# A change to a kernel

A Trainium2 kernel in Tile for eight cores. Each change is traced through the code before it is run; then its result is given, and at the end why.

## The inputs

From the reference program:

~~~python
kernel_name = 'mk_adaln_ffn_d1_seqx_r4_30d875'
~~~

The reference program's inputs, by name, type and shape, before any split over the cores:

~~~text
x: bfloat16 [2, 1024, 256]
cond_1024: bfloat16 [2, 256]
L0_cond_weight: bfloat16 [256, 256]
L0_ffn_router_w: bfloat16 [8, 256]
L0_ffn_router_b: bfloat16 [8]
L0_ffn_lang_w: bfloat16 [4, 256]
L0_ffn_lang_b: bfloat16 [4]
L0_ffn_w1: bfloat16 [8, 256, 1024]
L0_ffn_b1: bfloat16 [8, 1024]
L0_ffn_w2: bfloat16 [8, 1024, 256]
L0_ffn_b2: bfloat16 [8, 256]
~~~

## The kernel

This version passes the check below.

~~~python
from concourse import bass, mybir
from concourse.replica_groups import get_cc_xor_peer_info
P = 128
E = 8
J = 6
C = 16 * J
JG = 2
NG = J // JG
CG = 16 * JG
T = 2
D = 256
KD = 2
H = 1024
M = 8
NL = 4
J0 = 4
PARTS = ((1, 4), (4, 8))
PB = (128, 64)
F32 = mybir.dt.float32
BF = mybir.dt.bfloat16
ALU = mybir.AluOpType
ACTF = mybir.ActivationFunctionType
AX = mybir.AxisListType
ET = mybir.EngineType
ALL = ("core_a", "core_b", "hbm")
def input_shard_spec():
    return {
        "x": (None, ALL, None),
        "L0_ffn_w1": (ALL, None, None),
        "L0_ffn_b1": (ALL, None),
        "L0_ffn_w2": (ALL, None, None),
        "L0_ffn_b2": (ALL, None),
    }
def kernel(tc, ins, outs):
    nc = tc.nc
    out = outs[0]
    x = ins["x"]
    cond = ins["cond_1024"]
    W = ins["L0_cond_weight"]
    rw, rb = ins["L0_ffn_router_w"], ins["L0_ffn_router_b"]
    lw, lb = ins["L0_ffn_lang_w"], ins["L0_ffn_lang_b"]
    w1, b1, w2, b2 = ins["L0_ffn_w1"], ins["L0_ffn_b1"], ins["L0_ffn_w2"], ins["L0_ffn_b2"]
    G = [list(range(8))]
    V, A, PE, PL = nc.vector, nc.scalar, nc.tensor, nc.gpsimd
    with tc.sbuf_pool(name="sb", bufs=1) as sb, tc.psum_pool(name="ps", bufs=1) as ps:
        def st(shape, dt, name):
            return sb.tile(shape, dt, name=name)
        def pa(shape, dt):
            return ps.tile(shape, dt, name="pa", tag="pa", bufs=2)
        def pb(shape, dt):
            return ps.tile(shape, dt, name="pb", tag="pb", bufs=5)
        rx = [st([P, E, KD, CG], BF, f"rx{g}") for g in range(NG)]
        ry = [st([P, JG, D], BF, f"ry{g}") for g in range(NG)]
        ev = [st([P, E, D], BF, f"ev{t}") for t in range(T)]
        shared = [t[:] for t in rx + ry + ev]
        with tc.collective(replica_groups=G, shared_outs=shared, sems=2 * NG + 5) as cc, \
                tc.manual_schedule(engines={ET.PE, ET.DVE, ET.Activation, ET.SP, ET.Pool}):
            sx, sy, so = cc.sems[0:NG], cc.sems[NG:2 * NG], (cc.sems[2 * NG:2 * NG + 2], cc.sems[2 * NG + 2:])
            Wn = st([P, KD, D], BF, "Wn")
            nc.sync.dma_start(out=Wn[:], in_=W.rearrange("(k p) o -> p k o", p=P))
            cn = st([T, D], BF, "cn")
            nc.scalar.dma_start(out=cn[:], in_=cond[:, :])
            xn = st([P, T, D], BF, "xn")
            nc.sync.dma_start(out=xn[:], in_=x.rearrange("b p d -> p b d"))
            Rn = st([12, D], BF, "Rn")
            nc.sync.dma_start(out=Rn[4:12, :], in_=rw[:, :])
            nc.sync.dma_start(out=Rn[0:4, :], in_=lw[:, :])
            eps = st([P, 1], F32, "eps")
            V.memset(eps[:], 1e-8)
            warm = st([P, 1], F32, "warm")
            A.activation(out=warm[:], in_=eps[:], func=ACTF.Sqrt)
            ones = st([P, P], BF, "ones")
            V.memset(ones[:], 1.0)
            nines = st([2, P], BF, "nines")
            V.memset(nines[:], 9.0)
            lp = st([P, T, NL + 1], F32, "lp")
            V.memset(lp[:], 0.0)
            ident = st([P, P], BF, "ident")
            V.memset(ident[:], 0.0)
            PL.affine_select(out=ident[:], in_=ident[:], compare_op=ALU.not_equal, fill=1.0, base=0, pattern=[[-1, P]], channel_multiplier=1)
            brow = st([2, 12], BF, "brow")
            V.memset(brow[:], 0.0)
            tie = st([2, E], F32, "tie")
            PL.iota(tie[:], pattern=[[1, E]], base=0, channel_multiplier=0, allow_small_or_imprecise_dtypes=True)
            V.tensor_scalar(out=brow[:, 4:12], in0=tie[:], scalar1=-(2.0 ** -20), scalar2=None, op0=ALU.mult)
            nc.sync.dma_start(out=brow[0:1, 0:4], in_=lb.rearrange("(o n) -> o n", o=1))
            nc.sync.dma_start(out=brow[0:1, 4:12], in_=rb.rearrange("(o n) -> o n", o=1))
            tri = st([P, P], BF, "tri")
            PL.affine_select(out=tri[:], in_=ones[:], compare_op=ALU.is_ge, fill=0.0, base=0, pattern=[[1, P]], channel_multiplier=-1)
            iot = st([P, C], BF, "iot")
            PL.iota(iot[:], pattern=[[1, C]], base=1, channel_multiplier=0, allow_small_or_imprecise_dtypes=True)
            crow = st([1, E, 16], BF, "crow")
            PL.iota(crow[:], pattern=[[0, E], [1, 16]], base=1, channel_multiplier=0, allow_small_or_imprecise_dtypes=True)
            jrow = st([P, J], F32, "jrow")
            PL.iota(jrow[:], pattern=[[16, J]], base=0, channel_multiplier=0, allow_small_or_imprecise_dtypes=True)
            sel = st([2 * E, 2, E, 16], BF, "sel")
            V.memset(sel[:], 0.0)
            for q in range(2):
                PL.affine_select(out=sel[:, q], in_=sel[:, q], compare_op=ALU.not_equal, fill=1.0, base=-E * q, pattern=[[-1, E], [0, 16]], channel_multiplier=1)
            w1s = st([P, KD, H], BF, "w1s")
            nc.sync.dma_start(out=w1s[:], in_=w1[0].rearrange("(k p) h -> p k h", p=P))
            b1n = st([M, P], BF, "b1n")
            nc.sync.dma_start(out=b1n[:], in_=b1[0].rearrange("(m p) -> m p", p=P))
            w2s = st([P, M, D], BF, "w2s")
            nc.sync.dma_start(out=w2s[:], in_=w2[0].rearrange("(m p) d -> p m d", p=P))
            b2s = st([P, D], BF, "b2s")
            nc.sync.dma_start(out=b2s[:], in_=b2.broadcast_to([P, D]))
            fill_ps = ps.tile([P, P], F32, name="fill", tag="fill", bufs=1)
            def filler(n):
                for _ in range(n):
                    PE.matmul(fill_ps[:], lhsT=ones[:], rhs=ones[:], start=True, stop=True)
            filler(18)
            pc = pa([P, KD, T], BF)
            for k in range(KD):
                PE.transpose(pc[:, k, :], cn[:, k * P:(k + 1) * P], ident[0:T, 0:T])
            csq = st([P, KD, T], BF, "csq")
            A.activation(out=csq[:], in_=pc[:], func=ACTF.Square, scale=1.0 / 16)
            W2q = st([P, KD, D], BF, "W2q")
            V.tensor_tensor(out=W2q[:], in0=Wn[:], in1=Wn[:], op=ALU.mult)
            ys = st([P, KD, T], F32, "ys")
            V.tensor_scalar(out=ys[:], in0=pc[:], scalar1=1.0 / 16, scalar2=None, op0=ALU.mult)
            pWT = [pb([P, D], BF) for k in range(KD)]
            def wt(oc, ic):
                PE.transpose(pWT[oc][:, ic * P:(ic + 1) * P], Wn[:, ic, oc * P:(oc + 1) * P], ident[:])
            wt(0, 0)
            wt(0, 1)
            pd = pb([P, KD, T], F32)
            for oc in range(KD):
                for ic in range(KD):
                    PE.matmul(pd[:, oc, :], lhsT=W2q[:, ic, oc * P:(oc + 1) * P], rhs=csq[:, ic, :], start=ic == 0, stop=ic == KD - 1)
            wt(1, 0)
            wt(1, 1)
            sq = st([P, KD, T], F32, "sq")
            A.activation(out=sq[:], in_=pd[:], func=ACTF.Sqrt, bias=eps[:, 0:1])
            WT = st([P, KD, D], BF, "WT")
            A.copy(out=WT[:, 1], in_=pWT[1][:])
            Wy = st([P, KD, T, D], BF, "Wy")
            for t in range(T):
                for k in range(KD):
                    PL.tensor_scalar(out=Wy[:, k, t, :], in0=Wn[:, k, :], scalar1=ys[:, k, t:t + 1], scalar2=None, op0=ALU.mult)
            ysB = st([P, KD, T, 12], F32, "ysB")
            V.tensor_copy(out=ysB[:, :, :, 0:4], in_=ys[:].unsqueeze(3).broadcast_to([P, KD, T, 4]))
            V.tensor_scalar(out=ysB[:, :, :, 4:12], in0=ys[:].unsqueeze(3).broadcast_to([P, KD, T, 8]), scalar1=10.0, scalar2=None, op0=ALU.mult)
            V.tensor_copy(out=WT[:, 0], in_=pWT[0][:])
            dcol = st([P, KD, T], F32, "dcol")
            V.reciprocal(out=dcol[:], in_=sq[:])
            pxT = pb([P, KD, T, P], BF)
            for t in range(T):
                for k in range(KD):
                    PE.transpose(pxT[:, k, t, :], xn[:, t, k * P:(k + 1) * P], ident[:])
            xT = st([P, KD, T, P], BF, "xT")
            A.copy(out=xT[:], in_=pxT[:])
            A.activation(out=warm[:], in_=xT[:, 0, 0, 0:1], func=ACTF.Exp, scale=0.0)
            pRT = pa([P, KD, 12], BF)
            for k in range(KD):
                PE.transpose(pRT[:, k, :], Rn[:, k * P:(k + 1) * P], ident[0:12, 0:12])
            filler(3)
            RTb = pRT[:].unsqueeze(2).broadcast_to([P, KD, T, 12])
            dcb = dcol[:].unsqueeze(3).broadcast_to([P, KD, T, 12])
            dRh = st([P, KD, T, 12], BF, "dRh")
            V.tensor_tensor(out=dRh[:], in0=RTb, in1=dcb, op=ALU.mult)
            dRf = st([P, KD, T, 12], F32, "dRf")
            V.tensor_tensor(out=dRf[:], in0=RTb, in1=dcb, op=ALU.mult)
            dRl = st([P, KD, T, 12], BF, "dRl")
            V.tensor_tensor(out=dRl[:], in0=dRf[:], in1=dRh[:], op=ALU.subtract)
            dg = st([P, KD, T, P], BF, "dg")
            def diag(t):
                V.tensor_tensor(out=dg[:, :, t], in0=ident[:].unsqueeze(1).broadcast_to([P, KD, P]), in1=dcol[:, :, t:t + 1].broadcast_to([P, KD, P]), op=ALU.mult)
            diag(0)
            pM = pa([P, KD, T, 12], F32)
            for ic in range(KD):
                n = 0
                for part in (dRh, dRl):
                    for oc in range(KD):
                        PE.matmul(pM[:, ic], lhsT=WT[:, oc, ic * P:(ic + 1) * P], rhs=part[:, oc], start=n == 0, stop=n == 3)
                        n += 1
                    if ic == 0 and part is dRh:
                        filler(3)
            Mh = st([P, KD, T, 12], BF, "Mh")
            V.tensor_tensor(out=Mh[:], in0=pM[:], in1=ysB[:], op=ALU.mult)
            Mf = st([P, KD, T, 12], F32, "Mf")
            V.tensor_tensor(out=Mf[:], in0=pM[:], in1=ysB[:], op=ALU.mult)
            Ml = st([P, KD, T, 12], BF, "Ml")
            V.tensor_tensor(out=Ml[:], in0=Mf[:], in1=Mh[:], op=ALU.subtract)
            diag(1)
            pL = pa([P, T, 12], F32)
            PE.matmul(pL[:], lhsT=ones[0:2, :], rhs=brow[:].unsqueeze(1).broadcast_to([2, T, 12]), start=True, stop=False)
            PE.matmul(pL[:, :, 4:12], lhsT=nines[:], rhs=brow[:, 4:12].unsqueeze(1).broadcast_to([2, T, E]), start=False, stop=False)
            filler(1)
            pdr = [pb([P, D], F32) for t in range(T)]
            ph = [pb([P, D], F32) for t in range(T)]
            def d_matmul(t):
                for k in range(KD):
                    PE.matmul(pdr[t][:, k * P:(k + 1) * P], lhsT=ones[:], rhs=dg[:, k, t, :], start=True, stop=True)
            def h0_matmul(t):
                for k in range(KD):
                    PE.matmul(ph[t][:], lhsT=xT[:, k, t, :], rhs=Wy[:, k, t, :], start=k == 0, stop=k == 1)
            def logits(part):
                for t in range(T):
                    for k in range(KD):
                        PE.matmul(pL[:, t, :], lhsT=xT[:, k, t, :], rhs=part[:, k, t, :], start=False, stop=part is Ml and t == 1 and k == 1)
            drow = st([P, T, D], F32, "drow")
            d_matmul(0)
            A.copy(out=drow[:, 0, :], in_=pdr[0][:])
            filler(1)
            logits(Mh)
            filler(2)
            logits(Ml)
            h0_matmul(0)
            filler(8)
            d_matmul(1)
            pmisc = pa([P, 16], F32)
            PE.matmul(pmisc[:, 0:1], lhsT=crow[:].rearrange("p e c -> p (e c)"), rhs=ones[0:1, 0:1], start=True, stop=True)
            PE.matmul(pmisc[:, 8:16], lhsT=b1n[:], rhs=ident[0:M, 0:M], start=True, stop=True)
            h0_matmul(1)
            filler(3)
            h0 = st([P, T, D], BF, "h0")
            def h0_evac(t):
                V.tensor_tensor(out=h0[:, t, :], in0=ph[t][:], in1=drow[:, t, :], op=ALU.mult)
            nmx = st([P, T], F32, "nmx")
            V.tensor_reduce(out=nmx[:], in_=pL[:, :, 0:4], axis=AX.X, op=ALU.max, negate=True)
            for t in range(T):
                A.activation(out=lp[:, t, 0:4], in_=pL[:, t, 0:4], func=ACTF.Exp, bias=nmx[:, t:t + 1])
            A.copy(out=drow[:, 1, :], in_=pdr[1][:])
            misc = st([P, 16], F32, "misc")
            A.copy(out=misc[:, 0:1], in_=pmisc[:, 0:1])
            A.copy(out=misc[:, 8:16], in_=pmisc[:, 8:16])
            cst = st([P, J], F32, "cst")
            PL.tensor_scalar(out=cst[:], in0=jrow[:], scalar1=misc[:, 0:1], scalar2=None, op0=ALU.add)
            h0_evac(0)
            A.activation(out=warm[:], in_=lp[:, 1, 0:1], func=ACTF.Gelu)
            ew = st([P, T, 4], F32, "ew")
            V.tensor_tensor(out=ew[:], in0=lp[:, :, 0:4], in1=lp[:, :, 1:5], op=ALU.add)
            sl = st([P, T], F32, "sl")
            V.tensor_reduce(out=sl[:], in_=lp[:, :, 0:4], axis=AX.X, op=ALU.add)
            rl = st([P, T, E], F32, "rl")
            for t in range(T):
                V.scalar_tensor_tensor(
                    out=rl[:, t, :].rearrange("p (a i) -> p a i", a=2),
                    in0=pL[:, t, 4:12].rearrange("p (a i) -> p a i", a=2), scalar=sl[:, t:t + 1],
                    in1=ew[:, t, :].unsqueeze(1).broadcast_to([P, 2, 4]), op0=ALU.mult, op1=ALU.add)
            mx = st([P, T, 8], F32, "mx")
            for t in range(T):
                V.max(out=mx[:, t, :], in_=rl[:, t, :])
            mask = st([P, T, E], BF, "mask")
            V.tensor_tensor(out=mask[:], in0=rl[:], in1=mx[:, :, 1:2].broadcast_to([P, T, E]), op=ALU.is_ge)
            rs = st([P, T], F32, "rs")
            V.reciprocal(out=rs[:], in_=sl[:])
            h0_evac(1)
            z = st([P, T], F32, "z")
            PL.tensor_tensor(out=z[:].unsqueeze(2), in0=mx[:, :, 0:1], in1=mx[:, :, 1:2], op=ALU.subtract)
            PL.tensor_tensor(out=z[:], in0=z[:], in1=rs[:], op=ALU.mult)
            th = st([P, T], F32, "th")
            A.activation(out=th[:], in_=z[:], func=ACTF.Tanh, scale=0.05)
            hm = st([P, T, E], F32, "hm")
            PL.tensor_scalar(out=hm[:], in0=mask[:], scalar1=0.5, scalar2=None, op0=ALU.mult)
            filler(2)
            pp = pa([P, T, E], F32)
            PE.matmul(pp[:, 0, :], lhsT=tri[:], rhs=mask[:, 0, :], start=True, stop=True)
            PE.matmul(pp[:, 1, :], lhsT=ones[:], rhs=mask[:, 0, :], start=True, stop=False)
            PE.matmul(pp[:, 1, :], lhsT=tri[:], rhs=mask[:, 1, :], start=False, stop=True)
            pos = st([P, T, E, 2], BF, "pos")
            V.tensor_tensor(out=pos[:], in0=pp[:].unsqueeze(3).broadcast_to([P, T, E, 2]), in1=mask[:].unsqueeze(3).broadcast_to([P, T, E, 2]), op=ALU.mult)
            filler(6)
            Dm = [st([P, T, E, CG], BF, f"Dm{g}") for g in range(NG)]
            def tiles(g):
                return range(T) if g * JG < J0 else range(1, T)
            def one_hot(g):
                for t in tiles(g):
                    V.tensor_tensor(
                        out=Dm[g][:, t].rearrange("p e (c r) -> p e c r", r=2),
                        in0=iot[:, g * CG:(g + 1) * CG].rearrange("p (c r) -> p c r", r=2).unsqueeze(1).broadcast_to([P, E, CG // 2, 2]),
                        in1=pos[:, t].unsqueeze(2).broadcast_to([P, E, CG // 2, 2]), op=ALU.is_equal)
            snd = [st([P, E, KD, CG], BF, f"snd{g}") for g in range(NG)]
            pD = {}
            def dispatch(g):
                for k in range(KD):
                    pD[g, k] = pb([P, E, CG], F32)
                for t in tiles(g):
                    for k in range(KD):
                        PE.matmul(pD[g, k][:], lhsT=h0[:, t, k * P:(k + 1) * P], rhs=Dm[g][:, t], start=t == tiles(g)[0], stop=t == 1)
            def send_x(g):
                V.tensor_copy(out=snd[g][:, :, 0, :], in_=pD[g, 0][:])
                A.copy(out=snd[g][:, :, 1, :], in_=pD[g, 1][:])
                n = cc.remote_dma_broadcast_einops(rx[g][:], snd[g][:], remote_sem=sx[g], rearrange="R P S k c -> S P R k c")
                cc.wait_inc(sx[g], n, acquire=[rx[g][:]])
            gm = st([P, T, E], F32, "gm")
            pg = st([P, T, 2 * E], BF, "pg")
            one_hot(0)
            V.tensor_tensor(out=gm[:], in0=rl[:], in1=mx[:, :, 0:1].broadcast_to([P, T, E]), op=ALU.is_ge)
            PL.tensor_tensor(out=gm[:], in0=gm[:], in1=hm[:], op=ALU.subtract)
            PL.tensor_tensor(out=gm[:], in0=gm[:], in1=th[:].unsqueeze(2).broadcast_to([P, T, E]), op=ALU.mult)
            PL.tensor_tensor(out=pg[:, :, E:2 * E], in0=gm[:], in1=hm[:], op=ALU.add)
            A.copy(out=pg[:, :, 0:E], in_=pos[:, :, :, 0])
            dispatch(0)
            one_hot(1)
            dispatch(1)
            send_x(0)
            ppg = pa([2 * E, T, P], BF)
            for t in range(T):
                PE.transpose(ppg[:, t, :], pg[:, t, :], ident[:])
            one_hot(2)
            dispatch(2)
            send_x(1)
            pgT = st([2 * E, T, P], BF, "pgT")
            posB = st([P, T, P], BF, "posB")
            gateB = st([P, T, P], BF, "gateB")
            St = st([P, J, T, P], BF, "St")
            A.copy(out=pgT[:], in_=ppg[:])
            send_x(2)
            filler(4)
            ppb = [pa([P, T, P], F32) for q in range(2)]
            for q in range(2):
                PE.matmul(ppb[q][:], lhsT=sel[:, q].rearrange("p e c -> p (e c)"), rhs=pgT[:], start=True, stop=True)
            V.tensor_copy(out=posB[:], in_=ppb[0][:])
            V.tensor_copy(out=gateB[:], in_=ppb[1][:])
            def smat(j):
                t0 = 0 if j < J0 else 1
                V.scalar_tensor_tensor(out=St[:, j, t0:], in0=posB[:, t0:], scalar=cst[:, j:j + 1], in1=gateB[:, t0:], op0=ALU.is_equal, op1=ALU.mult)
            h1 = [st([P, M, JG, E, 16], BF, f"h1{g}") for g in range(NG)]
            y = [st([P, JG, D], BF, f"y{g}") for g in range(NG)]
            def mm1(g, m):
                p1 = pb([P, E, CG], F32)
                for k in range(KD):
                    PE.matmul(p1[:], lhsT=w1s[:, k, m * P:(m + 1) * P], rhs=rx[g][:, :, k, :], start=k == 0, stop=k == 1)
                A.activation(out=h1[g][:, m].rearrange("p j s c -> p s j c"), in_=p1[:].rearrange("p s (j c) -> p s j c", c=16), func=ACTF.Gelu, bias=misc[:, 8 + m:9 + m])
            def mm2(g, j):
                p2 = pb([P, D], F32)
                for m in range(M):
                    PE.matmul(p2[:], lhsT=h1[g][:, m, j], rhs=w2s[:, m, :], start=m == 0, stop=m == M - 1)
                V.tensor_tensor(out=y[g][:, j, :], in0=p2[:], in1=b2s[:], op=ALU.add)
            def send_y(g):
                n = cc.remote_dma_broadcast_einops(ry[g][:], y[g][:], remote_sem=sy[g], rearrange="R (S c) j d -> S (R c) j d")
                cc.wait_inc(sy[g], n, acquire=[ry[g][:]])
            osb = [st([P, D], BF, f"osb{t}") for t in range(T)]
            tiles_last = (J0 // JG - 1, NG - 1)
            def combine(po, t, g, c0, c1):
                for j in range(JG):
                    PE.matmul(po[:], lhsT=St[:, g * JG + j, t, :], rhs=ry[g][:, j, c0:c1], start=t == 0 and g == j == 0, stop=g == tiles_last[t] and j == JG - 1)
            def store(eng, t, p0, a, b):
                eng.dma_start(out=out[t, a * P:b * P, :].rearrange("(r p) d -> p r d", p=P)[p0:p0 + PB[t]], in_=ev[t][p0:p0 + PB[t], a:b, :])
            def send_o(t):
                n = PB[t]
                for arm in tc.SwitchCoreId([ET.Pool, ET.SP, ET.Activation], n=512):
                    rank = arm.logical % E
                    peers = [get_cc_xor_peer_info(arm.logical - rank + r, r, node_id_4=arm.node_id_4) for r in range(1, E)]
                    if rank:
                        to = peers[rank - 1]
                        q = [q for q, (a, b) in enumerate(PARTS) if a <= rank < b][0]
                        cc.remote_dma(ev[t][0:n, rank, :], osb[t][0:n, :], remote_sem=so[t][q], pid=to.peer_pid, routing_id=to.peer_routing_id, dma_engine_mask=to.peer_dma_mask)
                    if n < P:
                        inc = cc.remote_dma_broadcast_einops(ev[t][n:, :, :], osb[t][n:, :], remote_sem=so[t][-1], repeat="R P d -> S P R d")
                    if rank == 0:
                        nc.sync.dma_start(out=out[t, 0:n, :], in_=osb[t][0:n, :])
                        for q, (a, b) in enumerate(PARTS):
                            cc.wait_inc(so[t][q], sum(p.peer_dma_mask.bit_count() for p in peers[a - 1:b - 1]), acquire=[ev[t][0:n, a:b, :]])
                            store(nc.scalar if t and q else nc.sync, t, 0, a, b)
                    if n < P:
                        cc.wait_inc(so[t][-1], inc, acquire=[ev[t][n:, :, :]])
                        if rank == 0:
                            store(nc.sync, t, n, 0, E)
            for m in range(8):
                mm1(0, m)
            for m in range(3):
                mm1(1, m)
            mm2(0, 0)
            smat(0)
            smat(1)
            for m in range(3, 6):
                mm1(1, m)
            mm2(0, 1)
            send_y(0)
            smat(2)
            smat(3)
            for m in range(6, 8):
                mm1(1, m)
            mm1(2, 0)
            mm2(1, 0)
            mm1(2, 1)
            mm1(2, 2)
            mm1(2, 3)
            mm2(1, 1)
            send_y(1)
            smat(4)
            smat(5)
            for m in range(4, 8):
                mm1(2, m)
            po = pa([P, D], F32)
            combine(po, 0, 0, 0, D)
            combine(po, 0, 1, 0, D)
            V.tensor_tensor(out=osb[0][:], in0=po[:], in1=xn[:, 0, :], op=ALU.add)
            send_o(0)
            mm2(2, 0)
            mm2(2, 1)
            send_y(2)
            half = [pb([P, P], F32) for c in range(2)]
            for c in range(2):
                PE.matmul(half[c][:], lhsT=ident[:], rhs=xn[:, 1, c * P:(c + 1) * P], start=True, stop=False)
                for g in range(NG - 1):
                    combine(half[c], 1, g, c * P, (c + 1) * P)
            for c in range(2):
                combine(half[c], 1, NG - 1, c * P, (c + 1) * P)
            V.tensor_copy(out=osb[1][:, 0:P], in_=half[0][:])
            A.copy(out=osb[1][:, P:], in_=half[1][:])
            send_o(1)
~~~

## The check

Each version is built for the chip and then run in the instruction-level simulator with its race detector on. The run must end, and the outputs must be finite and agree with the reference within bounds. A version can fail by a data race, a semaphore race, a deadlock, NaN or inf, wrong values, a read of memory that it has not written, or a refusal by the build. The simulator fills memory that was never written with NaN and refuses most reads of bytes that still belong to an earlier tile. Tile gives a tile its slot at its first write; tiles of one tag take their slots in the order in which the code first writes them, while other ready work may be reordered; a deadlock over slots is found when the kernel is built. The race detector takes semaphore waits and drains, with what follows from them, as order. Queue order serves between TensorE's matmuls and transposes, except in the row-tile case below; on another engine it does not order a compute instruction's write after an earlier compute instruction's read, whatever the distance. It also counts as data races, when nothing orders them, two engines on one PSUM bank and 32-partition quadrant, reads included; two matmuls from different row tiles of one tiling mode into one bank and quadrant; and two Pool instructions in which different Q7 cores both read or both write the same 16 partitions, the cores being counted from each operand's start partition. A wait on an engine's compute instruction covers its earlier compute instructions. Most reads of SBUF or PSUM bytes last written under another tensor's name are refused, padding included.

## Change 1, to the kernel above

~~~diff
--- before.py
+++ after.py
@@ -324,11 +324,15 @@
                 for k in range(KD):
                     PE.matmul(p1[:], lhsT=w1s[:, k, m * P:(m + 1) * P], rhs=rx[g][:, :, k, :], start=k == 0, stop=k == 1)
                 A.activation(out=h1[g][:, m].rearrange("p j s c -> p s j c"), in_=p1[:].rearrange("p s (j c) -> p s j c", c=16), func=ACTF.Gelu, bias=misc[:, 8 + m:9 + m])
+            def mm2_part(g, j, p2, m0, m1):
+                p2 = pb([P, D], F32) if p2 is None else p2
+                for m in range(m0, m1):
+                    PE.matmul(p2[:], lhsT=h1[g][:, m, j], rhs=w2s[:, m, :], start=m == 0, stop=m == M - 1)
+                if m1 == M:
+                    V.tensor_tensor(out=y[g][:, j, :], in0=p2[:], in1=b2s[:], op=ALU.add)
+                return p2
             def mm2(g, j):
-                p2 = pb([P, D], F32)
-                for m in range(M):
-                    PE.matmul(p2[:], lhsT=h1[g][:, m, j], rhs=w2s[:, m, :], start=m == 0, stop=m == M - 1)
-                V.tensor_tensor(out=y[g][:, j, :], in0=p2[:], in1=b2s[:], op=ALU.add)
+                mm2_part(g, j, None, 0, M)
             def send_y(g):
                 n = cc.remote_dma_broadcast_einops(ry[g][:], y[g][:], remote_sem=sy[g], rearrange="R (S c) j d -> S (R c) j d")
                 cc.wait_inc(sy[g], n, acquire=[ry[g][:]])
@@ -337,8 +341,8 @@
             def combine(po, t, g, c0, c1):
                 for j in range(JG):
                     PE.matmul(po[:], lhsT=St[:, g * JG + j, t, :], rhs=ry[g][:, j, c0:c1], start=t == 0 and g == j == 0, stop=g == tiles_last[t] and j == JG - 1)
-            def store(eng, t, p0, a, b):
-                eng.dma_start(out=out[t, a * P:b * P, :].rearrange("(r p) d -> p r d", p=P)[p0:p0 + PB[t]], in_=ev[t][p0:p0 + PB[t], a:b, :])
+            def store(eng, t, p0, p1, a, b):
+                eng.dma_start(out=out[t, a * P:b * P, :].rearrange("(r p) d -> p r d", p=P)[p0:p1], in_=ev[t][p0:p1, a:b, :])
             def send_o(t):
                 n = PB[t]
                 for arm in tc.SwitchCoreId([ET.Pool, ET.SP, ET.Activation], n=512):
@@ -348,17 +352,17 @@
                         to = peers[rank - 1]
                         q = [q for q, (a, b) in enumerate(PARTS) if a <= rank < b][0]
                         cc.remote_dma(ev[t][0:n, rank, :], osb[t][0:n, :], remote_sem=so[t][q], pid=to.peer_pid, routing_id=to.peer_routing_id, dma_engine_mask=to.peer_dma_mask)
-                    if n < P:
-                        inc = cc.remote_dma_broadcast_einops(ev[t][n:, :, :], osb[t][n:, :], remote_sem=so[t][-1], repeat="R P d -> S P R d")
+                    if n < P and rank:
+                        cc.remote_dma_broadcast_einops(ev[t][n:, :, :], osb[t][n:, :], remote_sem=so[t][-1], repeat="R P d -> S P R d")
                     if rank == 0:
-                        nc.sync.dma_start(out=out[t, 0:n, :], in_=osb[t][0:n, :])
+                        nc.sync.dma_start(out=out[t, 0:P, :], in_=osb[t][:])
                         for q, (a, b) in enumerate(PARTS):
                             cc.wait_inc(so[t][q], sum(p.peer_dma_mask.bit_count() for p in peers[a - 1:b - 1]), acquire=[ev[t][0:n, a:b, :]])
-                            store(nc.scalar if t and q else nc.sync, t, 0, a, b)
+                            store(nc.scalar if t and q else nc.sync, t, 0, n, a, b)
                     if n < P:
-                        cc.wait_inc(so[t][-1], inc, acquire=[ev[t][n:, :, :]])
+                        cc.wait_inc(so[t][-1], 2 * (E - 1), acquire=[ev[t][n:, 1:, :]])
                         if rank == 0:
-                            store(nc.sync, t, n, 0, E)
+                            store(nc.sync, t, n, P, 1, E)
             for m in range(8):
                 mm1(0, m)
             for m in range(3):
@@ -375,22 +379,21 @@
             for m in range(6, 8):
                 mm1(1, m)
             mm1(2, 0)
+            mm1(2, 1)
             mm2(1, 0)
-            mm1(2, 1)
-            mm1(2, 2)
-            mm1(2, 3)
             mm2(1, 1)
             send_y(1)
             smat(4)
             smat(5)
-            for m in range(4, 8):
+            for m in range(2, 8):
                 mm1(2, m)
+            p2 = mm2_part(2, 0, None, 0, 2)
             po = pa([P, D], F32)
             combine(po, 0, 0, 0, D)
             combine(po, 0, 1, 0, D)
             V.tensor_tensor(out=osb[0][:], in0=po[:], in1=xn[:, 0, :], op=ALU.add)
             send_o(0)
-            mm2(2, 0)
+            mm2_part(2, 0, p2, 2, M)
             mm2(2, 1)
             send_y(2)
             half = [pb([P, P], F32) for c in range(2)]
~~~

### Trace

1. Hunks, in order.
 - (a) `mm2` is split into `mm2_part(g, j, p2, m0, m1)`. It touches tag `pb` (5 slots), `h1[g]`, `w2s` and `y[g]`.
 - (b) `store` takes `p1` instead of computing `p0 + PB[t]`.
 - (c) In `send_o`, the broadcast into `ev[t][n:]` is made only by ranks 1 to 7. Rank 0's own rows go out as `osb[t][:]`. The last wait becomes `2 * (E - 1)` with `acquire=[ev[t][n:, 1:, :]]`, and the last store covers ranks 1 to 7. Semaphore `so[1][-1]` is touched.
 - (d) `mm1(2, 1)` moves before `mm2(1, 0)`, and `mm1(2, 2)` and `mm1(2, 3)` move after `send_y(1)`.
 - (e) The first two matmuls of `mm2(2, 0)` move ahead of `po`; the other six stay after `send_o(0)`.

2. Hunk (a), ordinary call. `mm2(g, j)` calls `mm2_part(g, j, None, 0, 8)`. The tile is taken, m runs 0 to 7, `start` is true at m=0 and `stop` at m=7. Because `m1 == M`, the add into `y[g][:, j, :]` follows. This is the old body, instruction for instruction. The parameter `p2` shadows the later kernel local `p2`, and that local is assigned before it is passed. Nothing changes for the five plain calls.

3. Hunk (e), accumulation. Does the split group lose its partial sum? The first call issues m=0 with `start=True` and m=1 with `start=False`. `m1` is 2, so no add is made and `p2` is returned. The second call gets that tile, so `p2 is None` is false and no second slot is taken. It then issues m=2 to 7 without `start`, with `stop` at 7. Between the two calls TensorE writes only `po`, through four combine matmuls: two for g=0 and two for g=1. Tag `pa` has 2 banks, `pb` 5 and `fill` 1, which makes 8 banks, one each, since a `[128, 256]` F32 tile is 1 KiB padded to a bank. As the Trainium skill's PSUM page says, a first matmul clears bits only in its own 2 KiB bank over the quadrants written. `po` is in another bank, so the sum in `p2` survives.

4. Hunk (e), slots. Can holding `p2` open block something that `p2` needs? The `pb` first writes near it are `mm1(2,4)`, `mm1(2,5)`, `mm1(2,6)`, `mm1(2,7)`, `p2`, `mm2(2,1)`, `half[0]`, `half[1]`. No `pb` tile is first written between the two parts. `mm2(2,1)` needs the slot of an earlier `mm1`, freed by its Gelu, which waits for no later TensorE work. `half[0]` and `half[1]` likewise find slots of finished `mm1` tiles. `p2` is freed by a DVE add that stands after the `osb[0]` add. That add waits for `po`, whose matmuls precede the second part. `po` takes a `pa` slot; the last `pa` tiles are the two `ppb` tiles, long since read by the copies to `posB` and `gateB`. The order has no loop.

5. Hunk (e), operands. The first part reads `h1[2][:, 0, 0]` and `h1[2][:, 1, 0]`. Their Gelus come from `mm1(2,0)` and `mm1(2,1)`, both issued earlier. `w2s` is loaded near the start. All eight `mm1(2, m)` precede the first part, since `range(2, 8)` ends before it.

6. Hunk (d), coverage. Group 2 gets m=0 and m=1 first, then 2 to 7: each m once, where the old text had 0, 1, 2, 3, then 4 to 7. `mm2(1, 0)` reads `h1[1]` for m=0 to 7, which is complete after the `range(6, 8)` loop. `mm1(2, 1)` reads `rx[2]`, filled by `send_x(2)`, which every core issues much earlier; `mm1(2, 0)` already stood before `mm2(1, 0)` and needs the same data. Does a cross-core cycle arise? `send_y(1)` now waits on fewer group 2 matmuls than before, and the `rx[2]` transfer depends on no `y`. On the slots: `mm1(1,6)`, `mm1(1,7)`, `mm1(2,0)`, `mm1(2,1)`, `mm2(1,0)` are five first writes; `mm2(1,1)` reuses a slot freed by a Gelu. `smat(4)` and `smat(5)` come before `combine` for t=1, g=2 reads them. Quiet.

7. Hunk (b). For t=0, n=128 and the stores use `[0:128]`, as before. For t=1, n=64 and the part stores use `[0:64]`. The last one uses `p0=64, p1=128, a=1, b=8`: DRAM side `out[1, 128:1024, :]` viewed as p r d and cut to (64, 7, 256), source `ev[1][64:128, 1:8, :]` with shape (64, 7, 256). Shapes match, and the partition step stays in dim 0.

8. Hunk (c), coverage of `out`. For t=1, rank 0 writes rows 0 to 127 directly from `osb[1][:]`. Ranks 1 to 7 have partitions 0 to 63 from the PARTS stores, (1,4) and (4,8), and 64 to 127 from the last store. No row is missed and none is written twice, so no DRAM overlap appears. `osb[1][:]` has two writers, `V.tensor_copy` on columns 0 to 127 and `A.copy` on the rest, both issued before `send_o(1)`, with Tile tracking the read. For t=0 the slice `0:P` equals `0:n`.

9. Hunk (c), unwritten bytes. `ev[1][64:, 0, :]` is now written by nobody. Is it read or acquired? The acquire is `[n:, 1:, :]` and the store reads ranks 1 to 7. `ev[t][0:n, 0, :]` is likewise never read. Closed by `store(nc.sync, t, n, P, 1, E)`.

10. Hunk (c), the count. Senders into `so[1][-1]` are now ranks 1 to 7. The repeat form `"R P d -> S P R d"` delivers to each S, the sender included, so each core receives seven contributions. The wait is 14, hence 2 per sender. Does a sender give 2? The returned `inc` is not printed. The DMA page gives 16 SDMA engines per core, and eight destinations sharing them leaves 2 engines each. One increment from each participating engine then makes 2 per sender and 16 for all eight. With seven, 14 is the whole sum, so the wait needs every increment and no subset meets it. Had that sum been larger, subsets could satisfy the wait; had it been smaller, the wait would hang. The body of `remote_dma_broadcast_einops` is left out, so this stays an inference.

11. Does rank 0's missing broadcast leave a peer waiting? All eight cores wait for 14, which does not include rank 0. Rank 0 still reaches its wait and acquire. Unequal sending inside the arms is already used by `if rank:` around `cc.remote_dma`, whose receiver is only rank 0. Whether the builder insists that every member issue a broadcast is not in the printed lines. `so[1]` has three semaphores, `cc.sems[8:11]`, so index -1 is apart from q=0 and q=1.

12. Weighing. The TensorE reordering and the split group close fully; the store shapes and coverage of `out` close too. The riskiest access is the store of `ev[1][64:, 1:8, :]`, ordered by `cc.wait_inc(so[t][-1], 2 * (E - 1), ...)`, which holds if each sender gives 2, as 16 engines over 8 destinations suggests. If that were wrong, a hang or a semaphore race would come first. The forecast is a pass.

Verdict before the run: it passes the check (chance of passing: 80 in 100).

### Result

The version passed the check.

## Why change 1 passed

A near version read memory that it had not written, or went out of bounds:

~~~text
concourse.bass_interp.WorkerFailure: Worker process crashed during simulation: 1 (exit code 1)
Worker 1 raised RuntimeError: Attempt to read data for sbuf tensor ev1_107 (id: 13) accessed memory that's partially uninitialized
~~~

From that version to this one:

~~~diff
--- before.py
+++ after.py
@@ -342,6 +342,6 @@
                 for j in range(JG):
                     PE.matmul(po[:], lhsT=St[:, g * JG + j, t, :], rhs=ry[g][:, j, c0:c1], start=t == 0 and g == j == 0, stop=g == tiles_last[t] and j == JG - 1)
-            def store(eng, t, p0, a, b):
-                eng.dma_start(out=out[t, a * P:b * P, :].rearrange("(r p) d -> p r d", p=P)[p0:p0 + PB[t]], in_=ev[t][p0:p0 + PB[t], a:b, :])
+            def store(eng, t, p0, p1, a, b):
+                eng.dma_start(out=out[t, a * P:b * P, :].rearrange("(r p) d -> p r d", p=P)[p0:p1], in_=ev[t][p0:p1, a:b, :])
             def send_o(t):
                 n = PB[t]
@@ -356,12 +356,12 @@
                         cc.remote_dma_broadcast_einops(ev[t][n:, :, :], osb[t][n:, :], remote_sem=so[t][-1], repeat="R P d -> S P R d")
                     if rank == 0:
-                        nc.sync.dma_start(out=out[t, 0:n, :], in_=osb[t][0:n, :])
+                        nc.sync.dma_start(out=out[t, 0:P, :], in_=osb[t][:])
                         for q, (a, b) in enumerate(PARTS):
                             cc.wait_inc(so[t][q], sum(p.peer_dma_mask.bit_count() for p in peers[a - 1:b - 1]), acquire=[ev[t][0:n, a:b, :]])
-                            store(nc.scalar if t and q else nc.sync, t, 0, a, b)
+                            store(nc.scalar if t and q else nc.sync, t, 0, n, a, b)
                     if n < P:
-                        cc.wait_inc(so[t][-1], 2 * (E - 1), acquire=[ev[t][n:, :, :]])
+                        cc.wait_inc(so[t][-1], 2 * (E - 1), acquire=[ev[t][n:, 1:, :]])
                         if rank == 0:
-                            store(nc.sync, t, n, 0, E)
+                            store(nc.sync, t, n, P, 1, E)
             for m in range(8):
                 mm1(0, m)
~~~

The riskiest change is that rank 0 no longer broadcasts: the send now stands under `if n < P and rank:`. So no core writes `ev[1][64:, 0, :]`. That is harmless only if nothing reads those bytes. `store(nc.sync, t, n, P, 1, E)` takes slots 1 to 7, and `nc.sync.dma_start(out=out[t, 0:P, :], in_=osb[t][:])` sends rank 0's own 128 rows from `osb`.

The near version dropped the same send but still called `store(nc.sync, t, n, 0, E)`, with `osb[t][0:n, :]` covering only rows 0 to 63. Its message, "ev1_107 ... partially uninitialized", fits that store: seven slots written, slot 0 not. The message does not name the reading instruction, but the code leaves only this store: nothing but rank 0's stores reads `ev`, and the PARTS stores start at slot 1.

The count holds by a settled fact: this `repeat=` push into the SBUF tile `ev[1]` adds 2 per sender, so 7 senders give `2 * (E - 1)` = 14. `acquire=[ev[t][n:, 1:, :]]` covers the last store's source, so that store waits for 14. The deciding rule, no read of unwritten bytes, is the checker's, as the message shows. Chip behaviour: not run.

The trace in hindsight. Step 9 decided it: the acquire and the last store both start at slot 1, so the bytes rank 0 no longer sends have no reader. Step 7 and step 8 recount correctly: (64, 7, 256), and 128 rows from `osb[1][:]`.

Step 11 is false in "Rank 0 still reaches its wait": `cc.wait_inc` executes nothing by default. It holds only rank 0's later read, the last store; on the other cores the 14 is met at kernel end.

Step 10 guessed 2 per sender from 16 engines over 8 destinations; a settled fact gives the same 2, hence 14. Step 11's doubt about unequal broadcasts inside arms is settled by the pass.

To carry over. When one rank's send of its own share is dropped from a collective, check that every later read skips that rank's slot, that its rows reach the output by another path, and that the announced count is recomputed for the remaining senders.
